# A change to a kernel

A Trainium2 kernel in raw Bass. Each change is traced through the code before it is run; then its result is given, and at the end why.

## The inputs

The reference program's inputs, by name, type and shape:

~~~text
x: float32 [32, 128, 256]
ctx_1024: float32 [32, 128, 256]
mask_BxS2_ik0: int32 [32, 128]
g_xattn: float32 [2]
g_ffn: float32 [2]
L0_ffn_W: float32 [256, 256]
L0_ffn_Wp: float32 [64, 256]
L0_ffn_bp: float32 [64]
L0_ffn_sim: float32 [64, 4]
L0_ffn_temp: float32 [1]
L0_ffn_Wd0: float32 [1, 256]
L0_ffn_Wu0: float32 [256, 1]
L0_ffn_Wd1: float32 [2, 256]
L0_ffn_Wu1: float32 [256, 2]
L0_ffn_Wd2: float32 [4, 256]
L0_ffn_Wu2: float32 [256, 4]
L0_ffn_Wd3: float32 [8, 256]
L0_ffn_Wu3: float32 [256, 8]
L1_xattn_Wq: float32 [256, 256]
L1_xattn_Wk: float32 [256, 256]
L1_xattn_Wv: float32 [256, 256]
L1_xattn_Wo: float32 [256, 256]
L1_ffn_router_w: float32 [256, 8]
L1_ffn_w_in: float32 [8, 256, 256]
L1_ffn_b_in: float32 [8, 256]
L1_ffn_w_out: float32 [8, 256, 256]
L1_ffn_b_out: float32 [8, 256]
~~~

## The kernel

This version passes the check below. Parts that the changes do not touch are left out, as marked.

~~~python
from contextlib import ExitStack
import concourse.bass as bass
from concourse import mybir
F32 = mybir.dt.float32
F16 = mybir.dt.float16
U32 = mybir.dt.uint32
I32 = mybir.dt.int32
ALU = mybir.AluOpType
ACT = mybir.ActivationFunctionType
AX = mybir.AxisListType.X
BATCH, S, D = 32, 128, 256
KT = D // 128
# ... lines 13 to 18 left out
SMALL = PROJ + RSUM + NA
NE = 8
PROBS = 2
# ... lines 22 to 24 left out
FAR = 8
# ... lines 26 to 28 left out
WIDE = D + 1
LN_EPS = 1e-5
CLAMP_MAX = 4.605170185988092
C_BASE, C_K, C_V, C_Q, C_SMALL = 0, 256, 512, 768, 1024
C_ROUTER = C_SMALL + SMALL
WCOLS = C_ROUTER + NE
LAG = {"A": 0, "B": 1, "C": 2, "D": 3, "E": 4, "F": 5}
# ... lines 36 to 44 left out
class Step:
    def __init__(self, n, reg=None):
        self.n, self.reg = n, reg
# ... lines 48 to 50 left out
    def parity(self):
        return self.n % 2
    def times(self, k, plus=0):
        if self.reg is None:
            return self.n * k + plus
        return self.reg * (2 * k) + (self.n * k + plus)
    def done(self, per=1, back=0, short=0):
        return self.times(per, per * (1 - back) - short)
    def dma_done(self, per=16, back=0):
        half = self.n // 2 + 1 - back // 2
        return half * per if self.reg is None else self.reg * per + half * per
class Turns:
    def __init__(self, order):
        self.order = order
    def _before(self, t, name):
        n = 0
        for b in range(t + 1):
            for k, stage in self.order:
                if b == t and k == name:
                    return n
                n += 0 <= b - LAG[stage] < NP
        raise ValueError(name)
    def count(self, body, name, plus=0):
        if body.reg is None:
            return self._before(body.n, name) + plus
# ... lines 76 to 82 stand in the diff
        eng.wait_ge(sem, count)
def need_apart(eng, sem, count, passed):
    if isinstance(count, int):
        need(eng, sem, count)
    else:
        count = eng.to_reg(count)
        eng.wait_ge(passed, 1)
        eng.wait_ge(sem, count)
def run_bodies(eng, body, after_first=None, loop_to=LOOP_TO, beside=None):
    def active(t):
        return {s for s, lag in LAG.items() if 0 <= t - lag < NP}
    for t in range(LOOP_FROM):
        body(Step(t), active(t))
        if t == 0 and after_first:
            after_first()
        if beside:
            beside(t)
# ... lines 100 to 106 left out
class Block(Step):
# ... lines 108 to 111 left out
    def times(self, k, plus=0):
        if self.reg is None:
            return self.n * k + plus
        return self.reg * (FAR * k) + (self.n * k + plus)
    def dma_done(self, per=16, back=0):
        turns = self.n // FAR + 1 - back // FAR
        return turns * per if self.reg is None else self.reg * per + turns * per
# ... lines 119 to 132 left out
def build(nc, x, ctx, mask, gates_in, temp, bp, sim, wall, wp, wu, wo, w_in, b_in, w_out, b_out, decay, eye, before,
          routing, y_rows_in, left_rows_in, out):
    st = ExitStack()
    with st:
# ... lines 137 to 142 left out
        ident = sb("ident", [128, 128])
# ... lines 144 to 180 left out
        count = sb("count", [128, NE])
        n_blocks = sb("n_blocks", [128, NE])
        end = sb("end", [128, NE])
        skip = sb("skip", [128, NE])
# ... lines 185 to 206 left out
        x1 = two("x1", [128, 2, D])
# ... lines 208 to 215 left out
        xn = {k: sb(f"xn_{k}", [128, 2, D]) for k in "BC"}
        xn_e = two("xn_E", [128, 2 * TOP, WIDE])
        xt_hi = {k: sb(f"xt_hi_{k}", [128, KT, 256], F16) for k in "BCE"}
        xt_lo = {k: sb(f"xt_lo_{k}", [128, KT, 256], F16) for k in "BCE"}
# ... lines 220 to 273 left out
        xb = several("xb", FAR, [128, WIDE])
# ... lines 275 to 285 left out
        P = {n: bank(f"ps_{n}") for n in names}
# ... lines 287 to 289 left out
        bank_f = P["F"][:, :].rearrange("p (b d) -> p b d", b=2)
# ... lines 291 to 301 left out
        s_const = sem("constants_loaded")
        s_first = sem("first_constants_loaded")
# ... lines 304 to 323 left out
        s_xn = {k: sem(f"normed_{k}") for k in "ABCE"}
# ... lines 325 to 329 left out
        s_t_hi = sem("transposed_hi_copied")
        s_t_lo = sem("transposed_lo_copied")
        s_f = sem("base_product_made")
# ... lines 333 to 375 left out
        s_pad = sem("padding_zeroed")
        s_spare = sem("spare_rows_zeroed")
        s_xb = [sem(f"block_loaded{i}") for i in range(FAR)]
        s_xb_t = sem("block_transposed")
        s_xb_hi = sem("block_hi_copied")
        s_xb_lo = sem("block_lo_copied")
        s_h = sem("hidden_product_made")
        s_gelu = sem("gelu_made")
        s_h_hi = sem("hidden_hi_made")
        s_h_lo = sem("hidden_lo_made")
        s_y = sem("expert_product_made")
        s_y_row = sem("output_rows_taken")
        s_y_out = sem("expert_output_made")
        s_y_kept = [sem(f"expert_output_scattered{i}") for i in range(FAR)]
        s_got = [sem(f"outputs_loaded{i}") for i in range(PICK_BUFS)]
        s_half = sem("first_choice_added")
        s_fin = sem("output_made")
        s_out = [sem(f"output_stored{i}") for i in range(PICK_BUFS)]
        STACK_DMAS = 4 + 8
        N_CONST = 11
        N_IOTA = 2 * NA + 1 + 4
        scratch = [nc.dram_tensor(f"parts_scratch{i}", (len(KINDS), 128, KT * 256), F16, kind="Internal").ap()
                   for i in range(2)]
        store_x = nc.dram_tensor("store_x", (NE * CAP + SPARES * 128, WIDE), F32, kind="Internal").ap()
        store_y = nc.dram_tensor("store_y", (LEFT + TOP * TOKENS, D), F32, kind="Internal").ap()
        block = st.enter_context(nc.Block())
        def plan_reader(eng, line, shift, n, top):
            row_at, calls = LINES.index(line), []
            def entries(i, before, known=None):
                if known is not None and shift == 0:
                    return known
                at = i.times(1, 0 if before else shift)
                regs = [eng.alloc_register(f"{line}{len(calls)}_{k}") for k in range(n)]
                calls.append(regs)
                eng.reg_load(regs, table[0:1, row_at, at:at + n] if isinstance(at, int)
                             else table[0:1, row_at, bass.ds(at, n)])
                return [bass.RuntimeValue.of_register_unchecked(x).with_bounds(min_val=0, max_val=top) for x in regs]
            return entries
        @block.sync
        def _(sp):
# ... lines 416 to 418 left out
            def load_a(p):
                q = p.parity
                need_apart(sp, s_x1, p.done(2, back=2), s_zero)
                sp.dma_start(x_in[q][:, :, :], pair_rows(x, p).rearrange("b s d -> s b d")).then_inc(s_x[q], 16)
                need_apart(sp, s_kv, p.done(back=2), s_zero)
                sp.dma_start(c_in[q][:, :, :], pair_rows(ctx, p).rearrange("b s d -> s b d")).then_inc(s_c[q], 16)
            def load_c(p, body):
                q = p.parity
                need_apart(sp, s_k, p.done(back=2), s_zero)
                sp.dma_start(c_again[q][:, :, :],
                             pair_rows(ctx, p).rearrange("b s d -> s b d")).then_inc(s_c2[q], 16)
            def stack_keys(p):
                q = p.parity
                need_apart(sp, s_stacked[q], p.dma_done(16 * STACK_DMAS, back=2), s_zero)
# ... lines 433 to 436 left out
                need_apart(sp, s_score, p.done(4, back=2), s_zero)
# ... lines 438 to 440 left out
                                 scratch[q][c % 2].rearrange("(g r) c -> r g c", g=4)).then_inc(s_stacked[q], 16)
            def stack_queries(p, meanwhile):
                q = p.parity
                sp.wait_ge(s_q_hi, p.done())
                sp.wait_ge(s_q_lo, p.done())
                sp.dma_start(scratch[q][2:4].rearrange("n p c -> p n c"),
                             parts[q][:, 2:4, :, :].rearrange("p n k c -> p n (k c)")).then_inc(s_scratch[q], 16)
                meanwhile()
                sp.wait_ge(s_scratch[q], p.dma_done(32))
                for c in range(4):
                    for h in range(2):
                        at = 32 * c + HD * h
                        sp.dma_start(q_stack[q][at:at + HD, h, :, :, :].rearrange("r g k c -> r g (k c)"),
                                     scratch[q][2 + c // 2].rearrange("(g h r) c -> h r g c", g=4, h=2)[h])\
                            .then_inc(s_stacked[q], 16)
            load_a(Step(0))
            def load(sem_, dst, src):
                sp.dma_start(dst[tuple(slice(None) for _ in dst.shape)], src).then_inc(sem_, 16)
            load(s_first, decay_t, decay)
            load(s_first, gates_raw, gates_in.partition_broadcast(128))
            load(s_const, sim_t, sim)
            load(s_const, temp_t, temp.partition_broadcast(PROJ))
            load(s_const, bp_col, bp.rearrange("(p a) -> p a", a=1))
            load(s_const, wp_t, wp)
            sp.dma_start(w_f32[:, :, :], wall.rearrange("(k p) c -> p k c", p=128)).then_inc(s_wall, 16)
            load(s_const, ident, eye)
            load(s_const, mask_i, mask)
            load(s_const, route, routing)
            load(s_const, before_t, before)
            load(s_const, y_rows, y_rows_in)
            load(s_const, left_rows, left_rows_in)
            sp.wait_ge(s_zero, 4)
            sp.dma_start(small_bias[:, 0:PROJ], bp.partition_broadcast(128)).then_inc(s_const, 16)
            for i in range(3):
                sp.dma_start(wu_f32[32 * i:32 * i + RSUM, :], wu).then_inc(s_wup, 16)
            load(s_wo, wo_t, wo)
            def body(t, on):
                nxt = t - (-1)
                def loads():
                    if nxt.reg is not None or nxt.n < NP:
                        load_a(nxt)
                    c_next = nxt - LAG["C"]
                    if c_next.reg is not None or 0 <= c_next.n < NP:
                        load_c(c_next, t)
                if "C" in on:
                    stack_keys(t - LAG["C"])
                    stack_queries(t - LAG["C"], loads)
# ... lines 488 to 523 left out
            def load_block(i, at):
                if i.reg is not None or i.n >= FAR:
                    need_apart(sp, s_xb_t, i.done(back=FAR), s_zero)
                    need_apart(sp, s_y_row, i.done(back=FAR), s_zero)
                sp.dma_start(xb[i.n % FAR][:, :], store_x[bass.ds(at, 128), :]).then_inc(s_xb[i.n % FAR], 16)
            def sp_step(i, rows):
                if i.reg is not None or i.n + FAR - 1 < BLOCKS:
# ... lines 531 to 549 left out
        def _(pool):
# ... lines 551 to 565 left out
            def inverse_root(k, p):
                q = p.parity
# ... lines 568 to 570 left out
            def squared(p):
                q = p.parity
                pool.wait_ge(s_c[q], p.dma_done())
                need(pool, s_scan, p.done(back=2))
                pool.tensor_tensor(kv[q][:, :, :], c_in[q][:, :, :], c_in[q][:, :, :], ALU.mult).then_inc(s_kv, 1)
            def scatter(p):
                q = p.parity
# ... lines 578 to 584 left out
            def body(t, on):
                if "C" in on:
                    inverse_root("C", t - LAG["C"])
                if "B" in on:
                    p = t - LAG["B"]
                    pool.wait_ge(s_norm, p.done())
                    pool.tensor_tensor(inv_norm[:, :], norm2c[:, :], minus_half[:, 0:2], ALU.pow).then_inc(s_inv, 1)
                if "A" in on:
                    inverse_root("A", t - LAG["A"])
                if "E" in on:
                    inverse_root("E", t - LAG["E"])
                if "A" in on:
                    p = t - LAG["A"]
                    q = p.parity
                    pool.wait_ge(s_moved, p.done(2))
                    for b in range(2):
                        pool.tensor_tensor(x1[q][:, b, :], moved[:, b, :], x_in[q][:, b, :], ALU.add).then_inc(s_x1, 1)
                if "A" in on:
                    inverse_root("B", t - LAG["A"])
                if "F" in on:
                    scatter(t - LAG["F"])
                nxt = t - (-1)
                if nxt.reg is not None or nxt.n < NP:
                    squared(nxt)
            run_bodies(pool, body, after_first=setup, loop_to=LOOP_TO - 2)
            def scatter_block(i, _):
                need_apart(pool, s_y_out, i.done(), s_plan)
                pool.indirect_dma_start(store_y, bass.IndirectOffsetOnAxis(y_row[i.n % FAR][:, :], 0),
                                        y_out[i.n % FAR][:, :], None).then_inc(s_y_kept[i.n % FAR], 16)
            run_blocks(pool, scatter_block, BLOCKS, lambda i, before, known=None: None)
        @block.scalar
        def _(act):
            act.wait_ge(s_first, 32)
            act.activation(tanh_g[:, :], gates_raw[:, :], ACT.Tanh).then_inc(s_tanh, 1)
            def setup():
                act.wait_ge(s_set, 3)
                act.activation(temp_e[:, :], temp_e[:, :], ACT.Exp).then_inc(s_set_a, 1)
                act.wait_ge(s_const, 16 * N_CONST)
                act.activation(ident16[:, :], ident[:, :], ACT.Copy).then_inc(s_set_a, 1)
                act.wait_ge(s_wup, 48)
                act.wait_ge(s_zero, 2)
                act.activation(wu_parts[:, :], wu_f32[:, :], ACT.Copy).then_inc(s_whi, 1)
                act.wait_ge(s_set, 5 + 1)
                act.activation(w_hi[:, :, :], w_f32[:, :, :], ACT.Copy).then_inc(s_whi, 1)
            def hi(t, name, dst):
                act.wait_ge(s_t, T_TURNS.count(t, name, 1))
                act.activation(dst, bank_t, ACT.Copy).then_inc(s_t_hi, 1)
            def normed(k, p, src, read, dst=None):
                q = p.parity
                dst = dst or (lambda b: xn[k][:, b, :])
                need(act, s_t, read)
                act.wait_ge(s_shift[k], p.done())
                for b in range(2):
                    act.activation(dst(b), src(b), ACT.Identity, bias=shift[k][q][:, b:b + 1],
                                   scale=rstd[k][q][:, b:b + 1]).then_inc(s_xn[k], 1)
            def stored(p):
                def at(b):
                    i = p.times(2, b)
                    return xs[:, i, :] if isinstance(i, int) else xs[:, bass.ds(i, 1), :]
                return at
            def sigmoids(p, m):
                act.wait_ge(s_score, p.times(4, m + 1))
                need(act, s_pv, p.times(4, m + 1 - PROBS))
                for n in range(2):
                    ins = act.activation(prob[m % PROBS][:, 2 * n:2 * n + 2, :, :], bank_s[n], ACT.Sigmoid,
                                         scale=float(HD) ** -0.5)
                ins.then_inc(s_prob, 1)
            def part_hi(dst, ready, p, made):
                q = p.parity
                act.wait_ge(ready, p.done())
                need(act, s_scratch[q], p.dma_done(32, back=2))
# ... lines 656 to 663 stand in the diff
                    sigmoids(d, 0)
                if "C" in on:
                    normed("C", c, stored(c), T_TURNS.count(t - 1, "xc", 1)
                           if t.reg is not None or t.n > LAG["C"] else 0)
                if "C" in on:
                    part_hi(0, s_k, c, s_k_hi)
                if "D" in on:
                    sigmoids(d, 1)
                if "C" in on:
                    hi(t, "xc", xt_hi["C"][:, :, :].rearrange("p k (b s) -> p k b s", b=2))
                if "A" in on:
                    q = a.parity
                    act.wait_ge(s_shift["A"], a.done())
                    need(act, s_x2, a.done(back=2))
                    for b in range(2):
                        act.activation(x1[q][:, b, :], x_in[q][:, b, :], ACT.Identity, bias=shift["A"][q][:, b:b + 1],
                                       scale=ln_gain[:, b:b + 1]).then_inc(s_xn["A"], 1)
                if "D" in on:
                    sigmoids(d, 2)
                if "B" in on:
                    act.wait_ge(s_b, b_.times(B_STEPS, B_DIFF))
                    act.activation(lsig[:, :, :], ldiff[:, :, :], ACT.Sigmoid).then_inc(s_lsig, 1)
                    act.activation(lsig_n[:, :, :], ldiff[:, :, :], ACT.Sigmoid, scale=-1.0).then_inc(s_lsig, 1)
                if "E" in on:
                    need(act, s_scat[e.parity], e.dma_done(16 * 2 * TOP, back=2))
                    normed("E", e, lambda b: stored(e)(b).rearrange("p a d -> p (a d)").unsqueeze(1)
                           .broadcast_to([128, TOP, D]) if e.reg is not None else
                           stored(e)(b).unsqueeze(1).broadcast_to([128, TOP, D]), T_TURNS.count(t - 1, "xe", 1)
                           if t.reg is not None or t.n > LAG["E"] else 0,
                           lambda b: xn_e[e.parity][:, TOP * b:TOP * b + TOP, 0:D])
                if "C" in on:
                    part_hi(2, s_q, c, s_q_hi)
                if "E" in on:
                    hi(t, "xe", xt_hi["E"][:, :, :].rearrange("p k (b s) -> p k b s", b=2))
# ... lines 698 to 708 stand in the diff
                if "C" in on:
                    q = c.parity
                    act.wait_ge(s_v, c.done())
                    act.wait_ge(s_keep, c.done())
                    need(act, s_pv, c.done(4, back=2))
                    if t.reg is None:
                        act.wait_ge(s_iota, N_IOTA)
                    for b in range(2):
                        act.activation(v_wide[q][:, b, :, 0:4:3, :],
                                       bank_j[:, b, :].rearrange("p (n h d) -> p n h d", n=8, h=2),
                                       ACT.Copy, scale=keep[q][:, b:b + 1]).then_inc(s_v_wide, 1)
            def matrices(t):
                for n in SPLITS.get(t, ()):
                    act.wait_ge(s_ew[n % 2], 16 * (n // 2 + 1))
                    act.activation((win_hi, wout_hi)[n % 2][:, n // 2, :, :], w_stage[n % 2][:, :, :], ACT.Copy)\
                        .then_inc(s_ew_hi, 1)
# ... lines 725 to 730 left out
            def copy_hi(i):
                q = i.n % 2
                act.wait_ge(s_xb_t, i.done())
                if i.reg is not None or i.n >= 2:
                    act.wait_ge(s_h, i.done(back=2))
                act.activation(xb_hi[q][:, :, :], xb_banks[q], ACT.Copy).then_inc(s_xb_hi, 1)
            biases = bin_t[:, :, :].rearrange("p e m -> p (e m)")
            def gelu(i, at):
                q = i.n % 2
                if i.reg is not None or i.n >= 2:
                    need_apart(act, s_h_lo, i.done(back=2), s_tanh)
# ... lines 742 to 746 left out
                if i.reg is not None or i.n >= 2:
                    act.wait_ge(s_y, i.done(back=2))
                act.activation(h_hi[q][:, :, :], h_f32[q][:, :, :], ACT.Copy).then_inc(s_h_hi, 1)
            def act_step(i, bias_at):
                if i.reg is not None or i.n + 2 < BLOCKS:
                    copy_hi(i + 2)
                if i.reg is not None or 0 <= i.n + 1 < BLOCKS:
# ... lines 754 to 757 left out
        def _(pe):
            def split_mm(o, lhs, rhs, start=True, stop=True, skip=False):
                terms = [(l, r) for l, r in zip(lhs, rhs)]
                seq = []
                for (lh, ll), (rh, rl_) in terms:
                    seq += [(lh, rh), (lh, rl_), (ll, rh)]
                for i, (l, r) in enumerate(seq):
                    ins = pe.matmul(o, l, r, start=start and i == 0, stop=stop and i == len(seq) - 1,
                                    skip_group_check=skip)
                return ins
            def setup():
                pe.wait_ge(s_const, 16 * N_CONST)
# ... lines 770 to 782 left out
            def transposes(t, name, src):
                n = T_TURNS.count(t, name)
                need(pe, s_t_hi, n)
                need(pe, s_t_lo, n)
                for k in range(KT):
                    for b in range(2):
                        ins = pe.transpose(bank_t[:, k, b, :], src[:, b, 128 * k:128 * k + 128], ident[:, :])
                ins.then_inc(s_t, 1)
            def wcols(k, c, n):
                return w_hi[:, k, c:c + n], w_lo[:, k, c:c + n]
            def feature_major(t, name, c, xh, xl):
                for m in range(2):
                    ins = split_mm(bank_j[:, m, :], [wcols(k, c + 128 * m, 128) for k in range(KT)],
                                   [(xh[:, k, :], xl[:, k, :]) for k in range(KT)])
                return ins
            def scores(p, m):
                q, b, k = p.parity, m // 2, m % 2
                cut = slice(128 * b, 128 * b + 128)
                need(pe, s_prob, p.times(4, m))
                for g in range(4):
                    ins = pe.matmul(bank_s[g // 2][:, g % 2, :, :], k_stack[q][:, g, k, cut],
                                    q_stack[q][:, :, g, k, cut], start=True, stop=True)
                ins.then_inc(s_score, 1)
            def weigh(p, m):
                q, b, k = p.parity, m // 2, m % 2
                pe.wait_ge(s_prob, p.times(4, m + 1))
                for h in range(2):
                    for g in range(4):
                        ins = pe.matmul(bank_av[32 * g:32 * g + 32, k, b, :],
                                        v_wide[q][:, b, 4 * k + g, 2 * h:2 * h + 2, :].rearrange("p a d -> p (a d)"),
                                        prob[m % PROBS][:, g, h, :], start=(h == 0), stop=(h == 1))
# ... lines 814 to 822 stand in the diff
                    pe.wait_ge(s_kv, a.done())
                    need(pe, s_moved, a.done(2, back=1))
# ... lines 825 to 832 stand in the diff
                        acts = [(xt_hi["B"][:, k, cut], xt_lo["B"][:, k, cut]) for k in range(KT)]
                        ins = split_mm(g_small[:, b, :], acts, [wcols(k, C_SMALL, SMALL) for k in range(KT)])
                    ins.then_inc(s_g, 1)
                if "C" in on:
                    pe.wait_ge(s_c2[c.parity], c.dma_done())
                    transposes(t, "ctx", c_again[c.parity])
                if "B" in on:
                    need(pe, s_x2, b_.done(back=1))
# ... lines 841 to 848 stand in the diff
                    scores(d, 0)
                if "C" in on:
                    pe.wait_ge(s_t_hi, T_TURNS.count(t, "ctx", 1))
                    pe.wait_ge(s_t_lo, T_TURNS.count(t, "ctx", 1))
                    need(pe, s_v_wide, c.done(2, back=1))
                    feature_major(t, "k", C_K, ct_hi, ct_lo).then_inc(s_k, 1)
                if "F" in on:
                    pe.wait_ge(s_both, f.done())
                    need(pe, s_g_free, G_TURNS.count(t, "rank"))
                    pe.matmul(g_rank[:, 0, :], before_t[:, :], both[:, 0, :], start=True, stop=True)
                    pe.matmul(g_rank[:, 1, :], ones16[:, :], both[:, 0, :], start=True, stop=False)
                    pe.matmul(g_rank[:, 1, :], before_t[:, :], both[:, 1, :], start=False, stop=True)
                    pe.matmul(g_rank[:, 2, :], ones16[:, :], both[:, 0, :], start=True, stop=False)
                    pe.matmul(g_rank[:, 2, :], ones16[:, :], both[:, 1, :], start=False, stop=True).then_inc(s_g, 1)
                if "D" in on:
                    scores(d, 1)
                    need(pe, s_x3, d.done(back=1))
                    weigh(d, 0)
                if "C" in on:
                    pe.wait_ge(s_xn["C"], c.done(2))
                    transposes(t, "xc", xn["C"])
# ... lines 870 to 872 left out
                if "C" in on:
                    pe.wait_ge(s_t_hi, T_TURNS.count(t, "xc", 1))
                    pe.wait_ge(s_t_lo, T_TURNS.count(t, "xc", 1))
                    pe.wait_ge(s_k_hi, c.done())
                    pe.wait_ge(s_k_lo, c.done())
                    feature_major(t, "q", C_Q, xt_hi["C"], xt_lo["C"]).then_inc(s_q, 1)
                if "E" in on:
                    pe.wait_ge(s_xn["E"], e.done(2))
                    transposes(t, "xe", xn_e[e.parity][:, 0:2 * TOP:TOP, 0:D])
# ... lines 882 to 884 left out
                if "C" in on:
                    pe.wait_ge(s_q_hi, c.done())
                    pe.wait_ge(s_q_lo, c.done())
                    for b in range(2):
                        cut = slice(128 * b, 128 * b + 128)
                        ins = split_mm(bank_j[:, b, :], [(ct_hi[:, k, cut], ct_lo[:, k, cut]) for k in range(KT)],
                                       [wcols(k, C_V, D) for k in range(KT)])
                    ins.then_inc(s_v, 1)
                if "E" in on:
                    pe.wait_ge(s_t_hi, T_TURNS.count(t, "xe", 1))
                    pe.wait_ge(s_t_lo, T_TURNS.count(t, "xe", 1))
                    need(pe, s_g_free, G_TURNS.count(t, "logits"))
                    for b in range(2):
                        cut = slice(128 * b, 128 * b + 128)
                        acts = [(xt_hi["E"][:, k, cut], xt_lo["E"][:, k, cut]) for k in range(KT)]
                        ins = split_mm(g_logits[:, b, :], acts, [wcols(k, C_ROUTER, NE) for k in range(KT)])
# ... lines 901 to 906 stand in the diff
                    for b in range(2):
                        ins = pe.transpose(g_down[:, b, :], down_parts[:, b, :], ident16[:, :])
                    ins.then_inc(s_g, 1)
                if "D" in on:
                    pe.wait_ge(s_av, d.done())
                    for b in range(2):
                        for k in range(KT):
                            ins = pe.matmul(bank_o[:, b, :], av[:, k, b, :], wo_t[:, k, :], start=(k == 0),
                                            stop=(k == KT - 1))
                    ins.then_inc(s_o, 1)
                if "B" in on:
                    pe.wait_ge(s_g_free, G_TURNS.count(t, "down", 1))
                    for b in range(2):
                        ins = pe.matmul(bank_f[:, b, :], down_t[:, b, :], wu_parts[:, :], start=False, stop=(b == 1),
                                        skip_group_check=True)
                    ins.then_inc(s_up, 1)
# ... lines 923 to 926 left out
            def transpose_block(i):
                q = i.n % 2
                pe.wait_ge(s_xb[i.n % FAR], i.dma_done())
                if i.reg is not None or i.n >= 2:
                    pe.wait_ge(s_xb_hi, i.done(back=2))
                    pe.wait_ge(s_xb_lo, i.done(back=2))
                for k in range(KT):
                    ins = pe.transpose(xb_banks[q][:, k, :], xb[i.n % FAR][:, 128 * k:128 * k + 128], ident[:, :])
                ins.then_inc(s_xb_t, 1)
            first_hi, first_lo, second_hi, second_lo = (
                w[:, :, :, :].rearrange("p e k d -> p (e k d)") for w in (win_hi, win_lo, wout_hi, wout_lo))
            copies = []
            def copied(at):
                reg = pe.alloc_register(f"entry_copy{len(copies)}")
                copies.append(reg)
                pe.reg_mov(reg, at)
                return bass.RuntimeValue.of_register_unchecked(reg).with_bounds(min_val=at.min_val, max_val=at.max_val)
            def layer1(i, at):
# ... lines 945 to 947 left out
                if i.reg is not None or i.n >= 2:
                    pe.wait_ge(s_gelu, i.done(KT, back=2))
                for m in range(KT):
                    ins = split_mm(hid_banks[q][:, m, :],
# ... lines 952 to 954 left out
                ins.then_inc(s_h, 1)
            def layer2(i, at):
# ... lines 957 to 959 left out
                if i.reg is not None or i.n >= 2:
                    pe.wait_ge(s_y_out, i.done(back=2))
                split_mm(y_banks[q], [(h_hi[q][:, k, :], h_lo[q][:, k, :]) for k in range(KT)],
# ... lines 963 to 965 left out
            def pe_step(i, weights_at):
                if i.reg is not None or i.n + 2 < BLOCKS:
                    transpose_block(i + 2)
                if i.reg is not None or 0 <= i.n + 1 < BLOCKS:
# ... lines 970 to 974 left out
        def _(dve):
# ... lines 976 to 980 left out
            def setup():
                dve.wait_ge(s_const, 16 * N_CONST)
# ... lines 983 to 1005 left out
            def statistics(k, p, src):
                q = p.parity
                for b in range(2):
                    dve.bn_stats(stats[k][:, b, :], src(b)).then_inc(s_stats[k], 1)
                yield
# ... lines 1011 to 1013 left out
                yield
                dve.wait_ge(s_aggr[k], p.done(2))
                dve.tensor_scalar(var[k][q][:, :], mv[k][q][:, :, 1], LN_EPS, None, ALU.add).then_inc(s_var[k], 1)
            def shifts(k, p):
                q = p.parity
                dve.wait_ge(s_rstd[k], p.done())
                dve.scalar_tensor_tensor(out=shift[k][q][:, :], in0=mv[k][q][:, :, 0], scalar=-1.0,
                                         in1=rstd[k][q][:, :], op0=ALU.mult, op1=ALU.mult).then_inc(s_shift[k], 1)
            def wait_shift(k, p):
                yield
                shifts(k, p)
# ... lines 1025 to 1032 left out
            def lo(t, name, hi_part, dst):
                n = T_TURNS.count(t, name, 1)
                dve.wait_ge(s_t_hi, n)
                dve.tensor_tensor(dst, bank_t, hi_part, ALU.subtract).then_inc(s_t_lo, 1)
            def part_lo(n, made_hi, p, made):
                q = p.parity
# ... lines 1039 to 1041 left out
            class Chain:
                def __init__(self, s, p, per):
                    self.s, self.p, self.per, self.n = s, p, per, 0
                def link(self, ins):
                    self.n += 1
                    ins.then_inc(self.s, 1)
# ... lines 1048 to 1051 left out
            def adapter_norms(t, p):
                dve.wait_ge(s_g, G_TURNS.count(t, "small", 1))
                dve.tensor_tensor(small[:, :, :], g_small, small_bias[:, :].unsqueeze(1)
                                  .broadcast_to([128, 2, SMALL]), ALU.add).then_inc(s_small, 1)
                yield
# ... lines 1057 to 1061 left out
                yield
# ... lines 1063 to 1066 left out
            def adapter_gates(p):
# ... lines 1068 to 1070 left out
                yield
                ch.after()
                ch.link(dve.tensor_reduce(lmax[:, :], lg[:, :, :], AX, ALU.max))
                yield
# ... lines 1075 to 1077 left out
                yield
# ... lines 1079 to 1081 left out
                yield
                ch.after()
                ch.link(dve.tensor_reduce(lwin[:, :], lcode[:, :, :], AX, ALU.max))
                yield
                ch.after()
                ch.link(dve.tensor_tensor(picked[:, :, :], adapter_id[:, :, :], wide(lwin, RSUM), ALU.is_equal))
                yield
                ch.after()
                ch.link(dve.tensor_tensor(down[:, :, :], picked[:, :, :], small[:, :, PROJ:PROJ + RSUM], ALU.mult))
                yield
                dve.wait_ge(s_lsig, p.done(2))
                ch.link(dve.reciprocal(lrec[:, :, :], lsig_n[:, :, :]))
                yield
                ch.after()
                ch.link(dve.tensor_tensor(lexp[:, :, :], lsig[:, :, :], lrec[:, :, :], ALU.mult))
                yield
                ch.after()
                ch.link(dve.tensor_reduce(lsum[:, :], lexp[:, :, :], AX, ALU.add))
                yield
                ch.after()
                ch.link(dve.reciprocal(ltop[:, :], lsum[:, :]))
                yield
                ch.after()
                ch.link(dve.tensor_tensor(down_g[:, :, :], down[:, :, :], wide(ltop, RSUM), ALU.mult))
                yield
                ch.after()
                ch.link(dve.tensor_copy(down_parts[:, :, 0:RSUM], down_g[:, :, :]))
                yield
# ... lines 1110 to 1112 left out
                yield
# ... lines 1114 to 1121 left out
            def router_choices(p, ch):
# ... lines 1123 to 1125 left out
                yield
# ... lines 1127 to 1129 left out
                yield
                for b in range(2):
                    ch.link(dve.max_index(rindex[:, b, :], rmax[:, b, :], rl[:, b, :]))
                yield
                ch.after()
                ch.link(dve.tensor_copy(chosen[:, :, :], rindex[:, :, 0:TOP]))
                yield
# ... lines 1137 to 1140 left out
                yield
# ... lines 1142 to 1145 left out
            def ranks(t, p):
                ch = Chain(s_r, p, RANK_STEPS)
                if p.reg is None and p.n == 0:
                    dve.wait_ge(s_run, 1)
                need(dve, s_r, p.done(RANK_STEPS, back=1) if p.reg is not None or p.n > 0 else 0)
                dve.wait_ge(s_g, G_TURNS.count(t, "rank", 1))
                ch.link(dve.tensor_tensor(rank[:, :, :], g_rank[:, 0:2, :], running[:, :].unsqueeze(1)
                                          .broadcast_to([128, 2, NE]), ALU.add))
                yield
                ch.after()
                ch.link(dve.tensor_tensor(running[:, :], running[:, :], g_rank[:, 2, :], ALU.add))
                yield
# ... lines 1158 to 1161 left out
                yield
# ... lines 1163 to 1165 left out
                yield
                need_apart(dve, s_scat[p.parity], p.dma_done(16 * 2 * TOP, back=2), s_zero)
                at = p.times(1)
                rows = y_rows[:, at:at + 1, :] if isinstance(at, int) else y_rows[:, bass.ds(at, 1), :]
                dve.tensor_copy(xn_e[p.parity][:, :, D:WIDE], rows.rearrange("p a c -> p (a c)").unsqueeze(2))
                ch.after()
                dve.tensor_copy(slot_u[p.parity][:, :], slot[:, :, :].rearrange("p b k -> p (b k)"))\
                    .then_inc(s_slot, 1)
            def in_turn(*chains):
                chains = list(chains)
                while chains:
                    chains = [c for c in chains if next(c, chains) is not chains]
            def body(t, on):
                a, b_, c, d, e, f = (t - lag for lag in LAG.values())
                def gain():
                    dve.wait_ge(s_rstd["A"], a.done())
                    dve.tensor_scalar(ln_gain[:, :], rstd["A"][a.parity][:, :], tanh_g[:, 0:1], None, ALU.mult)\
                        .then_inc(s_gain, 1)
                    yield
                    dve.wait_ge(s_gain, a.done())
                    dve.scalar_tensor_tensor(out=shift["A"][a.parity][:, :], in0=mv["A"][a.parity][:, :, 0],
                                             scalar=-1.0, in1=ln_gain[:, :], op0=ALU.mult, op1=ALU.mult)\
                        .then_inc(s_shift["A"], 1)
                def stored_statistics(k, p, made):
                    need_apart(dve, made, p.done(), s_zero)
                    yield from statistics(k, p, stored(p))
# ... lines 1192 to 1200 stand in the diff
                if "C" in on:
                    lo(t, "ctx", ct_hi[:, :, :].rearrange("p k (b s) -> p k b s", b=2),
                       ct_lo[:, :, :].rearrange("p k (b s) -> p k b s", b=2))
                in_turn(*([loaded_statistics()] if "A" in on else []), *([adapter_norms(t, b_)] if "B" in on else []),
                        *([wait_shift("C", c)] if "C" in on else []))
# ... lines 1206 to 1213 stand in the diff
                    need(dve, s_x1, a.done(2, back=1))
                    for b in range(2):
                        dve.tensor_tensor(moved[:, b, :], x1[a.parity][:, b, :], bank_r[:, b, :], ALU.mult)\
                            .then_inc(s_moved, 1)
                def next_statistics():
                    need_apart(dve, s_x1, a.done(2), s_zero)
                    yield from statistics("B", a, lambda b: x1[a.parity][:, b, :])
                    yield
# ... lines 1222 to 1229 stand in the diff
                    lo(t, "xc", xt_hi["C"][:, :, :].rearrange("p k (b s) -> p k b s", b=2),
# ... lines 1231 to 1236 stand in the diff
                    if "C" in on:
                        part_lo(2, s_q_hi, c, s_q_lo)
                    yield
                    yield
# ... lines 1241 to 1252 stand in the diff
                                             in1=pair_of(xs, d), op0=ALU.mult, op1=ALU.add).then_inc(s_x3, 1)
                if "B" in on:
                    dve.wait_ge(s_up, b_.done())
                    dve.scalar_tensor_tensor(out=pair_of(xs, b_), in0=bank_f, scalar=tanh_g[:, 2:3],
                                             in1=x1[b_.parity][:, :, :], op0=ALU.mult, op1=ALU.add)\
                        .then_inc(s_x2, 1)
            def matrices(t):
                for n in SPLITS.get(t, ()):
                    dve.wait_ge(s_ew_hi, n + 1)
                    dve.tensor_tensor((win_lo, wout_lo)[n % 2][:, n // 2, :, :], w_stage[n % 2][:, :, :],
                                      (win_hi, wout_hi)[n % 2][:, n // 2, :, :], ALU.subtract).then_inc(s_ew_lo, 1)
            run_bodies(dve, body, after_first=setup, beside=matrices)
            steps = 0
            def planned(ins):
                nonlocal steps
                steps += 1
                ins.then_inc(s_plan, 1)
# ... lines 1270 to 1278 left out
            planned(dve.tensor_tensor(count[:, :], running[:, :], const(K_CAP, NE), ALU.subtract))
            planned(dve.tensor_tensor(over[:, :, :], const(K_THR, NE * (TOKENS // 128))
                                      .rearrange("p (e j) -> p e j", e=NE), count[:, :].unsqueeze(2)
# ... lines 1282 to 1286 left out
            planned(dve.tensor_scalar(skip[:, :], n_blocks[:, :], -128.0, float(CAP), ALU.mult, ALU.add))
            blocks = route[0:1, K_BLK:K_BLK + PLANNED].unsqueeze(2).broadcast_to([1, PLANNED, NE])
            planned(dve.tensor_tensor(passed[:, :, :], over_rows(end[0:1, :], PLANNED), blocks, ALU.is_le))
            planned(dve.tensor_tensor(skipped[:, :, :], passed[:, :, :], over_rows(skip[0:1, :], PLANNED), ALU.mult))
# ... lines 1291 to 1316 left out
            def copy_lo(i):
                q = i.n % 2
                dve.wait_ge(s_xb_hi, i.done())
                if i.reg is not None or i.n >= 2:
                    dve.wait_ge(s_h, i.done(back=2))
                dve.tensor_tensor(xb_lo[q][:, :, :], xb_banks[q], xb_hi[q][:, :, :], ALU.subtract)\
                    .then_inc(s_xb_lo, 1)
            def take_rows(i):
                n, col = i.n % FAR, i.times(1)
                need_apart(dve, s_xb[n], i.dma_done(), s_plan)
                if i.reg is not None or i.n >= FAR:
                    need_apart(dve, s_y_kept[n], i.dma_done(back=FAR), s_plan)
                dve.tensor_tensor(y_row[n][:, :], xb[n][:, D:WIDE], left_rows[:, col:col + 1] if isinstance(col, int)
                                  else left_rows[:, bass.ds(col, 1)], ALU.max).then_inc(s_y_row, 1)
            def hidden_lo(i):
                q = i.n % 2
                dve.wait_ge(s_h_hi, i.done())
                if i.reg is not None or i.n >= 2:
                    dve.wait_ge(s_y, i.done(back=2))
# ... lines 1336 to 1338 left out
            def add_bias(i, at):
                n = i.n % FAR
                if i.reg is not None or i.n >= FAR:
                    need_apart(dve, s_y_kept[n], i.dma_done(back=FAR), s_plan)
# ... lines 1343 to 1345 left out
            def dve_step(i, out_bias_at):
                if i.reg is not None or i.n + 2 < BLOCKS:
                    copy_lo(i + 2)
                    take_rows(i + 2)
                if i.reg is not None or 0 <= i.n + 1 < BLOCKS:
# ... lines 1351 to 1374 left out
def kernel(**inputs):
# ... lines 1376 to 1392 left out
    arrays = {
        "x": a["x"], "ctx": a["ctx_1024"], "mask": a["mask_BxS2_ik0"].T,
# ... lines 1395 to 1399 left out
        "decay": decay.astype(f), "eye": np.eye(128, dtype=f),
# ... lines 1401 to 1415 left out
~~~

## The check

Each version is built for the chip and then run in the instruction-level simulator with its race detector on. The run must end, and the outputs must be finite and agree with the reference within bounds. A version can fail by a data race, a semaphore race, a deadlock, NaN or inf, wrong values, a read of memory that it has not written, or a refusal by the build. The simulator fills memory that was never written with NaN and refuses most reads of bytes that still belong to an earlier tile. The race detector takes semaphore waits and drains, with what follows from them, as order. Queue order serves between TensorE's matmuls and transposes, except in the row-tile case below; on another engine it does not order a compute instruction's write after an earlier compute instruction's read, whatever the distance. It also counts as data races, when nothing orders them, two engines on one PSUM bank and 32-partition quadrant, reads included; two matmuls from different row tiles of one tiling mode into one bank and quadrant; and two Pool instructions in which different Q7 cores both read or both write the same 16 partitions, the cores being counted from each operand's start partition. A wait on an engine's compute instruction covers its earlier compute instructions. Most reads of SBUF or PSUM bytes last written under another tensor's name are refused, padding included.

## Change 1, to the kernel above

~~~diff
--- before.py
+++ after.py
@@ -76,7 +76,7 @@
         k = len(self.order)
         at = self._before(LOOP_FROM, name)
         return body.times(k, at - k * LOOP_FROM + plus)
-T_TURNS = Turns([("xb", "B"), ("ctx", "C"), ("xc", "C"), ("xe", "E")])
+T_TURNS = Turns([("ctx", "C"), ("xc", "C"), ("xe", "E"), ("xb", "A")])
 G_TURNS = Turns([("small", "B"), ("rank", "F"), ("logits", "E"), ("down", "B")])
 def need(eng, sem, count):
     if not isinstance(count, int) or count > 0:
@@ -656,8 +656,6 @@
                 act.activation(parts[q][:, dst, :, :], bank_j, ACT.Copy).then_inc(made, 1)
             def body(t, on):
                 a, b_, c, d, e, f = (t - lag for lag in LAG.values())
-                if "B" in on:
-                    hi(t, "xb", xt_hi["B"][:, :, :].rearrange("p k (b s) -> p k b s", b=2))
                 if "C" in on:
                     hi(t, "ctx", ct_hi[:, :, :].rearrange("p k (b s) -> p k b s", b=2))
                 if "D" in on:
@@ -698,11 +696,15 @@
                 if "D" in on:
                     sigmoids(d, 3)
                 if "A" in on:
-                    normed("B", a, lambda b: x1[a.parity][:, b, :], T_TURNS.count(t, "xb", 1) if "B" in on else 0)
+                    normed("B", a, lambda b: x1[a.parity][:, b, :], T_TURNS.count(t - 1, "xb", 1)
+                           if t.reg is not None or t.n > 0 else 0)
                 if "D" in on:
                     act.wait_ge(s_pv, d.done(4))
                     need(act, s_o, d.done(back=1))
                     act.activation(av[:, :, :, :], bank_av, ACT.Copy).then_inc(s_av, 1)
+                if "A" in on:
+                    need(act, s_f, a.done(back=1))
+                    hi(t, "xb", xt_hi["B"][:, :, :].rearrange("p k (b s) -> p k b s", b=2))
                 if "B" in on:
                     act.wait_ge(s_g, G_TURNS.count(t, "down", 1))
                     act.activation(down_t[:, :, :], g_down, ACT.Copy).then_inc(s_g_free, 1)
@@ -814,9 +816,6 @@
                 ins.then_inc(s_pv, 1)
             def body(t, on):
                 a, b_, c, d, e, f = (t - lag for lag in LAG.values())
-                if "B" in on:
-                    pe.wait_ge(s_xn["B"], b_.done(2))
-                    transposes(t, "xb", xn["B"])
                 if "A" in on:
                     if t.reg is None:
                         pe.wait_ge(s_first, 32)
@@ -825,8 +824,8 @@
                     pe.matmul(P["R"][:, :], decay_t[:, :], kv[a.parity][:, :, :].rearrange("p b d -> p (b d)"),
                               start=True, stop=True).then_inc(s_scan, 1)
                 if "B" in on:
-                    pe.wait_ge(s_t_hi, T_TURNS.count(t, "xb", 1))
-                    pe.wait_ge(s_t_lo, T_TURNS.count(t, "xb", 1))
+                    pe.wait_ge(s_t_hi, T_TURNS.count(t - 1, "xb", 1))
+                    pe.wait_ge(s_t_lo, T_TURNS.count(t - 1, "xb", 1))
                     need(pe, s_g_free, G_TURNS.count(t, "small"))
                     for b in range(2):
                         cut = slice(128 * b, 128 * b + 128)
@@ -841,8 +840,9 @@
                     for b in range(2):
                         cut = slice(128 * b, 128 * b + 128)
                         acts = [(xt_hi["B"][:, k, cut], xt_lo["B"][:, k, cut]) for k in range(KT)]
-                        split_mm(bank_f[:, b, :], acts, [wcols(k, C_BASE, D) for k in range(KT)],
-                                 start=(b == 0), stop=False, skip=True)
+                        ins = split_mm(bank_f[:, b, :], acts, [wcols(k, C_BASE, D) for k in range(KT)],
+                                       start=(b == 0), stop=False, skip=True)
+                    ins.then_inc(s_f, 1)
                 if "D" in on:
                     pe.wait_ge(s_stacked[d.parity], d.dma_done(16 * STACK_DMAS))
                     pe.wait_ge(s_v_wide, d.done(2))
@@ -901,6 +901,9 @@
                     ins.then_inc(s_g, 1)
                 if "D" in on:
                     weigh(d, 3)
+                if "A" in on:
+                    pe.wait_ge(s_xn["B"], a.done(2))
+                    transposes(t, "xb", xn["B"])
                 if "B" in on:
                     pe.wait_ge(s_down, b_.done())
                     pe.wait_ge(s_g_free, G_TURNS.count(t, "down"))
@@ -1192,9 +1195,6 @@
                 def loaded_statistics():
                     need_apart(dve, s_x[a.parity], a.dma_done(), s_zero)
                     yield from statistics("A", a, lambda b: x_in[a.parity][:, b, :])
-                if "B" in on:
-                    lo(t, "xb", xt_hi["B"][:, :, :].rearrange("p k (b s) -> p k b s", b=2),
-                       xt_lo["B"][:, :, :].rearrange("p k (b s) -> p k b s", b=2))
                 router = Chain(s_e, f, E_STEPS)
                 in_turn(*([stored_statistics("C", c, s_x2)] if "C" in on else []),
                         *([router_choices(f, router)] if "F" in on else []))
@@ -1206,8 +1206,6 @@
                 in_turn(*([stored_statistics("E", e, s_x3)] if "E" in on else []), *([gain()] if "A" in on else []))
                 if "C" in on:
                     dve.tensor_copy(keep[c.parity][:, :], pair_of(keep_all, c)).then_inc(s_keep, 1)
-                if "E" in on:
-                    shifts("E", e)
                 def moves():
                     dve.wait_ge(s_scan, a.done())
                     dve.wait_ge(s_xn["A"], a.done(2))
@@ -1222,8 +1220,6 @@
                     yield
                     shifts("B", a)
                 def keys_and_queries():
-                    yield
-                    yield
                     part_lo(0, s_k_hi, c, s_k_lo)
                     yield
                     yield
@@ -1231,6 +1227,8 @@
                        xt_lo["C"][:, :, :].rearrange("p k (b s) -> p k b s", b=2))
                 in_turn(*([ranks(t, f)] if "F" in on else []), *([adapter_gates(b_)] if "B" in on else []),
                         *([keys_and_queries()] if "C" in on else []))
+                if "E" in on:
+                    shifts("E", e)
                 if "A" in on:
                     moves()
                 def copies():
@@ -1241,12 +1239,16 @@
                     if "E" in on:
                         lo(t, "xe", xt_hi["E"][:, :, :].rearrange("p k (b s) -> p k b s", b=2),
                            xt_lo["E"][:, :, :].rearrange("p k (b s) -> p k b s", b=2))
-                in_turn(*([next_statistics()] if "A" in on else []), copies())
+                in_turn(copies(), *([next_statistics()] if "A" in on else []))
                 if "E" in on:
                     dve.wait_ge(s_g, G_TURNS.count(t, "logits", 1))
                     dve.tensor_copy(rl[:, :, :], g_logits).then_inc(s_rl, 1)
                     dve.wait_ge(s_rl, e.done())
                     dve.sem_inc(s_g_free, 1)
+                if "A" in on:
+                    need(dve, s_f, a.done(back=1))
+                    lo(t, "xb", xt_hi["B"][:, :, :].rearrange("p k (b s) -> p k b s", b=2),
+                       xt_lo["B"][:, :, :].rearrange("p k (b s) -> p k b s", b=2))
                 if "D" in on:
                     dve.wait_ge(s_o, d.done())
                     dve.scalar_tensor_tensor(out=pair_of(xs, d), in0=bank_o, scalar=tanh_g[:, 1:2],
~~~

### Trace

1. The hunks in order.
 - `T_TURNS` becomes ctx, xc, xe, xb, with xb now under stage "A" (lag 0) instead of "B" (lag 1). This renumbers a body's xb counts on `s_t`, `s_t_hi` and `s_t_lo`.
 - ACT: the `hi` of xb leaves the top of the body for a place after `av`, behind `need(act, s_f, a.done(back=1))`. `normed("B")` takes its `s_t` count from `t - 1`.
 - PE: the xb transposes (`xn["B"]`, `bank_t`, `ident`) move from the top of body t to after `weigh(d, 3)` of the preceding body. The small product waits on `T_TURNS.count(t - 1, "xb", 1)`. The base product into `bank_f` increments `s_f`.
 - DVE: `lo` of xb moves after the `rl` copy. `shifts("E")` moves after the ranks/gates/keys group. Two yields leave `keys_and_queries`. `copies()` goes ahead of `next_statistics()`.

2. Turn counts: do all three engines keep one order? PE runs ctx, xc, xe, xb; ACT runs `hi` in that order; DVE runs `lo` in that order. At t=0 only xb is active, so its turn is 0 and it leaves `s_t`=1. At t=1 the small product waits for `count(0,"xb",1)`=1, and the new xb turn starts at 1. At t=2, ctx is turn 2, xc 3, xb 4. In the steady state k=4, and `t - 1` lowers the count by exactly the four turns between successive xb entries. At t=NP stage A is off and B is on, and `count(NP-1,"xb",1)` names the last xb turn. The counts agree.

3. `xt_hi["B"]` and `xt_lo["B"]` are single buffers. They are now written at the end of body t for p=t and read in body t+1. Can body t overwrite what body t's own small and base products still read? Both writers need `s_f` at `a.done(back=1)`, which is a.n. Body 0 needs 0. Body 1 needs 1, which is the base product of p=0, made in body 1 by PE before its xb transposes. `s_f` sits on the last base matmul; matmuls complete in program order, so the earlier small product is covered too. `sem("base_product_made")` is declared. For the opposite direction the small product waits for both `s_t_hi` and `s_t_lo`. This buffer is ordered.

4. `xn["B"]`: ACT rewrites it in body t only after `s_t` reaches `count(t-1,"xb",1)`, so the previous transpose has read it. At t=0 the guard gives 0. PE waits `s_xn["B"]` at `a.done(2)`, which is 2 at t=0. `bank_t`: `transposes` needs all earlier hi and lo turns, and `lo` waits for the matching `hi`, so ACT and DVE do not read that bank together.

5. Could the new order deadlock? PE's xb transpose waits for `normed("B")`, which waits for `shifts("B")` in `next_statistics`. Ahead of that, DVE runs `part_lo(2)`, needing ACT's `part_hi(2)` and PE's q product, then `lo` of xe, needing PE's xe transposes. Both PE items precede the xb transposes. ACT's `normed("E")` needs the moved `shifts("E")`. Before it DVE needs `s_lsig`, which ACT issues ahead of `normed("E")`. PE's q product needs `part_lo(0)` and `lo` of xc, both in the DVE group before `shifts("E")`. The earlier `part_lo(0)` needs `s_k_hi` from ACT's `part_hi(0)`, which needs PE's k product; that precedes rank on PE, and `ranks` waits on rank anyway. ACT's `av` needs `weigh(d, 3)`, which precedes the xb transposes. PE's `o` needs `s_av`, and ACT issues that ahead of `hi` of xb. DVE's `lo` of xb then precedes `s_o` and `s_up`, which it does not depend on. No cycle appears in the printed lines.

6. Removed block on PE: which waits guarded the old first xb transpose, and do they still? It ran first in body 1, since B has lag 1. `run_bodies` calls `body(Step(0), ...)` and only afterwards, at `if t == 0 and after_first`, calls `after_first()`. PE's `setup` opens with `pe.wait_ge(s_const, 16 * N_CONST)`. So the old transposes came after the constants had landed.

7. The new transposes run in body 0, because "A" is active at t=0. They read `ident[:, :]` as an operand. Who writes it? `load(s_const, ident, eye)` on the SP queue, incrementing `s_const`. The eleven `s_const` loads are sim, temp, bp, wp, ident, mask, route, before, y_rows, left_rows and small_bias, matching `N_CONST = 11`.

8. Does any wait ahead of the body-0 transpose cover that DMA? PE in body 0 waits for `s_first` at 32 (decay and gates only), `s_kv`, and `s_xn["B"]`≥2. `need(pe, s_t_hi, 0)` emits nothing. Backwards from `s_xn["B"]`: ACT waits for `s_shift["B"]`, DVE for `s_rstd["B"]`, Pool for the variance, DVE for `s_x1`, Pool for `s_moved`, DVE for `s_scan` and `s_xn["A"]`. The loads at the bottom are `s_x`, `s_c` and `s_first`.
 ACT's printed `s_const` wait is inside its `setup`, and so is DVE's; ACT and Pool pass theirs as `after_first`, as DVE does, so these run after body 0. Pool's lines 551 to 565 and DVE's 976 to 980 are left out and not relied on. No printed wait closes it.

9. Might SP's issue order serve? x, ctx, decay and gates are issued before ident, so their completion says nothing about a later DMA. The Trainium skill's DMA page, moreover, says completion is not FIFO per issuing engine and that the ordering available is the completion semaphore. The write of `ident` by DMA and its read by the first xb transposes are therefore unordered.

10. Would the bytes have landed in time? The body-0 transposes sit behind a long chain of statistics, scan, moves and second statistics, while ident queues behind the large `w_f32` load. It may well have arrived, giving right values, or it may not, giving a read of unwritten memory. Either way the pair is unordered on every schedule.

11. Remaining places. The small product reads `w_hi`/`w_lo` in body 1, after `setup`, as before. `hi` and `lo` at t=0 read only `bank_t` and `xt_hi["B"]`, and need no constant. Operand kinds are unchanged, so nothing new arises for the build.

12. Weighing: the turn counts, the `s_f` guards and the engine order hold. The missing order on `ident` in body 0 is met first and is certain; reading unwritten bytes is only possible on a slow load. The forecast is a data race between the load of `ident` and the first xb transposes.

Verdict before the run: it fails with a data race (chance of passing: 6 in 100).

### Result

The version failed with a data race.

~~~text
RaceCondition: Single-core race (core 0)
READ(ident) without proper synchronization with prior op WRITE(ident) that updates constants_loaded to 80, but this READ only waited on constants_loaded >= 0. The prior op is SDMA packets on HWDGE queue of SP (qSPDynamicHW) engines 0,1,2,3,4,5,6,7,8,9,10,11,12,13,14,15 (#9 on engine 0).
Prior Instruction I-61 :  SP DMACopy out=[dt.float32@ident_set:[[128, 128], [1, 128]]] in=[dt.float32@in_eye_set:[[128, 128], [1, 128]]] queue=qSPDynamicHW mode=Copy oob_is_err=True cce_op=AluOpType.bypass single_packet=False ant_dge_precooked=True  update:S[constants_loaded]+=16
Current Instruction I-2453 :  PE Matmult wait:S[normed_B]>=2 out=[dt.float32@ps_T_set:[[512, 128], [1, 128]]] in=[dt.float32@ident_set:[[128, 128], [1, 128]], dt.float32@xn_B_set:[[512, 128], [1, 128]]] start_tensor_calc=True stop_tensor_calc=True is_transpose=True tile_size=(128, 128) tile_position=(0, 0) 
~~~

## Trying a fix

Steps 6 to 9 found this fault: I-61 is the load of `ident`, the fifth printed `s_const` load (`constants_loaded` 80), and I-2453 the body-0 xb transpose, which waits only for `normed_B` >= 2. PE must wait for all eleven increments, 176, before that transpose; a partial count could be met by later loads' increments.

~~~diff
--- before.py
+++ after.py
@@ -903,4 +903,6 @@
                     weigh(d, 3)
                 if "A" in on:
+                    if t.reg is None and t.n == 0:
+                        pe.wait_ge(s_const, 16 * N_CONST)
                     pe.wait_ge(s_xn["B"], a.done(2))
                     transposes(t, "xb", xn["B"])
~~~

The full count orders the load of `ident` before every PE transpose, since later ones follow in program order. The new risk is a deadlock: SP's `small_bias` load waits for `s_zero` >= 4, whose increments are in left-out lines. DVE's `setup` cannot supply them, as it waits for `s_const` first; Pool's body 0 does not need the xb turn. Left-out PE setup lines may also touch a bank that body 0 now uses. A pass is likelier than not. Chance of passing: 77 in 100.

The patched version passed the check.

The run confirms that the full-count wait orders the `ident` load before the body-0 transposes and that no deadlock follows; the patched version was not run on a chip. It cures the fault with more order than needed: the ten other loads, `small_bias` among them, need not precede these transposes. It cures the fault as "PE must wait for all eleven" says; that holds for a wait on `s_const`, and only while they share it; a semaphore for `ident` alone would serve too. The change stays whole.

## Why change 1 failed

The deciding rule is the Trainium skill's DMA page: only the full completion increment says that the data has landed. Before the change the first xb transposes stood in body 1, behind the wait in PE's `setup`; that PE passes its `setup` to `run_bodies` as Pool and DVE do is likely, but the call is not printed. A chip is exposed as well and could transpose with stale bytes (not run).

The trace in hindsight. Steps 7 and 8 decided it and hold. Steps 6 and 11 for PE and step 8 for ACT rest on `run_bodies` calls that are left out, and step 8's "Pool for the variance" on the left-out body of `inverse_root`; the result supports the absence of order. The patched version keeps the new turns, `s_f` guards and engine order, so its pass settles, for the simulator, the doubts closed in steps 2 to 5. Step 10's question of late bytes stays open, since the run stopped at the race.

To carry over. When an instruction moves to an earlier place, check that the write of each of its operands, constants included, is still ordered before it: for an SP DMA, as here, by a full-count wait on its own engine or on one that it waits for, and not only in a setup that now runs later. If the wait is moved forward, check that nothing it waits for depends on what it now holds back.
